# A change to a kernel

A Trainium2 kernel in raw Bass. Each change is traced through the code before it is run; then its result is given, and at the end why.

## The inputs

From the reference program:

~~~python
kernel_name = 'mk_gnn_preln_d1_gnn_r8_5d2c8e'
~~~

The reference program's inputs, by name, type and shape:

~~~text
x: float32 [6250, 256]
src: int32 [200000]
dst: int32 [200000]
edge_weight: float32 [200000]
L0_gnn_wq: float32 [256, 256]
L0_gnn_bq: float32 [256]
L0_gnn_wk: float32 [256, 256]
L0_gnn_bk: float32 [256]
L0_gnn_wv: float32 [256, 256]
L0_gnn_bv: float32 [256]
L0_gnn_ws: float32 [256, 256]
L0_gnn_bs: float32 [256]
L0_gnn_we: float32 [1, 1]
L0_gnn_be: float32 [1]
L0_gnn_g1: float32 [256]
L0_gnn_b1: float32 [256]
L0_gnn_g2: float32 [256]
L0_gnn_b2: float32 [256]
L0_gnn_w_ff1: float32 [256, 512]
L0_gnn_b_ff1: float32 [512]
L0_gnn_w_ff2: float32 [512, 256]
L0_gnn_b_ff2: float32 [256]
~~~

## The kernel

This version passes the check below. Parts that the changes do not touch are left out, as marked.

~~~python
from contextlib import ExitStack
import concourse.bass as bass
from concourse import mybir
F32 = mybir.dt.float32
BF16 = mybir.dt.bfloat16
I32 = mybir.dt.int32
I16 = mybir.dt.int16
ALU = mybir.AluOpType
ACT = mybir.ActivationFunctionType
AX_X = mybir.AxisListType.X
P = 128
J = 4
C = P * J
U = 8
HALF = 4
S = 8
G = 8
WC = G // 2
LEAD = 4
CHUNK_BITS = 15
CHUNKS = 1 << CHUNK_BITS
# ... lines 22 to 27 left out
def gnn_layer(nc, x, src, dst, edge_weight, wq, bq, wk, bk, wv, bv, ws, bs, we, be, g1, b1, g2, b2,
# ... lines 29 to 37 left out
    B = ceil_div(N, P)
    NB = B + 1
    T = ceil_div(E, C)
    TP = ceil_div(T, G) * G
    NW = TP // G
    EP = TP * C
    R = EP // P
    RG = ceil_div(R, P)
    FULL_R, LEFT = E // P, E % P
    FULL_G = FULL_R // P
    EDGE_P = 125
    EDGE_N = E // EDGE_P
    XG = FULL // 4
    PARTS = [(0, 4), (4, XG), (XG, 2 * XG), (2 * XG, 3 * XG), (3 * XG, B)]
    MEASURED = [XG, 17, 22, 26, 30, 34, 39, 44, B]
    NORM_AT = [2, 5, 7]
# ... lines 54 to 59 stand in the diff
    LOOPED = B * 4 // 5
    TAIL = B - LOOPED
    MOST_TRIPS = TRIPS + LOOPED + 1
    ASIDE = 6
    ROUND = CHUNKS + TP
    assert D == 2 * P and REST > 0 and FULL % 4 == 0 and B * P < PAD_DST and (B + 1) * TP + U < CHUNKS and S == G
    assert E == EDGE_P * EDGE_N and LEFT > 0 and FULL_G == RG - 1 and NW % 2 == 1 and HEAD + LOOPED <= 512 and 2 * (NB + 1) <= P and NB < 63 and S * J == 32 and B > 32 and TP + U + HALF <= HEAD <= 500
    ctx = ExitStack()
    with ctx:
        def sb(name, shape, dt=F32):
            return ctx.enter_context(nc.sbuf_tensor(name, shape, dt))
        def sem(name):
            return ctx.enter_context(nc.semaphore(name))
# ... lines 73 to 78 left out
        ident = sb("ident", [P, P])
# ... lines 80 to 84 left out
        h_in, hT_e, u_e = (bias[:, k, :] for k in range(3))
        uT_e = u_e
# ... lines 87 to 117 left out
        banks = [ctx.enter_context(nc.psum_tensor(f"bank{k}", [P, 512], F32)) for k in range(8)]
# ... lines 119 to 121 left out
        ROWS = S * J * D1
        rows = part(ROWS).rearrange("p (u j n) -> p u j n", u=S, j=J)
# ... lines 124 to 138 left out
        below, full_chunks, full_7, steps, first_step, end_step, shift_chunks = (part(1) for _ in range(7))
# ... lines 140 to 186 left out
        ident_set, consts, pads_set = sem("ident_set"), sem("consts"), sem("pads_set")
        x_in = [sem(f"x_in{k}") for k in range(5)]
        x_rest_in, x_zero = sem("x_rest_in"), sem("x_zero")
        w_in, biases_in, ws_in = sem("w_in"), sem("biases_in"), sem("ws_in")
        list_in, src_in, ew_in, ends_in = sem("list_in"), sem("src_in"), sem("ew_in"), sem("ends_in")
        src_cast, tab_turned, tab_copied = sem("src_cast"), sem("tab_turned"), sem("tab_copied")
        wT_ready, wT_copied, wqk_ready, wqk_copied = sem("wT_ready"), sem("wT_copied"), sem("wqk_ready"), sem("wqk_copied")
        bias_link, biases_split = sem("bias_link"), sem("biases_split")
        stats_done, ln_link, var_done, std_done, rstd_done, ln_done = (sem(n) for n in ("stats_done", "ln_link", "var_done", "std_done", "rstd_done", "ln_done"))
        h_done, h_done_by_pool, scaled, hT_ready, hT_copied = (sem(n) for n in ("h_done", "h_done_by_pool", "scaled", "hT_ready", "hT_copied"))
        h_out = [sem(f"h_out{k}") for k in range(5)]
        q_ready, hi_done, rest_done, mid_done, lo_done = (sem(n) for n in ("q_ready", "hi_done", "rest_done", "mid_done", "lo_done"))
        identity_added = sem("identity_added")
        rows_in = [[sem(f"rows_in{u}_{j}") for j in range(J)] for u in range(S)]
        plan_consts, dst_cast, dst_out, falls_done, ends_compared, chunks_counted, steps_known, sums_known, marked, counts_ready, rows_copied, free_ready, plan_done = (
            sem(n) for n in ("plan_consts", "dst_cast", "dst_out", "falls_done", "ends_compared", "chunks_counted", "steps_known", "sums_known", "marked",
                             "counts_ready", "rows_copied", "free_ready", "plan_done"))
        plan = sem("plan")
        idx_set, dst_in = sem("idx_set"), sem("dst_in")
# ... lines 206 to 216 left out
        def layer_variance(dve, turn, first, end):
            blocks = slice(first, end)
            m, v, t = mean[:, blocks], rstd[:, blocks], tmp[:, blocks]
            dve.wait_ge(stats_done, turn + 1)
# ... lines 221 to 223 left out
            dve.wait_ge(ln_link, 2 * turn + 2)
            nc.vector.scalar_tensor_tensor(out=t, in0=t, scalar=0.25, in1=t, op0=ALU.mult, op1=ALU.mult).then_inc(ln_link, 1)
            dve.wait_ge(ln_link, 2 * turn + 3)
            nc.vector.scalar_tensor_tensor(out=v, in0=v, scalar=1.0 / D, in1=t, op0=ALU.mult, op1=ALU.add).then_inc(var_done, 1)
        def layer_deviation(act, turn, first, end):
            act.wait_ge(var_done, turn + 1)
            nc.scalar.activation(tmp[:, first:end], rstd[:, first:end], ACT.Sqrt, bias=eps[:, 0:1]).then_inc(std_done, 1)
        def layer_factors(dve, turn, first, end):
            blocks = slice(first, end)
            dve.wait_ge(std_done, turn + 1)
            nc.vector.reciprocal(rstd[:, blocks], tmp[:, blocks]).then_inc(rstd_done, 1)
            dve.wait_ge(rstd_done, turn + 1)
# ... lines 236 to 243 left out
        outside = part(C, BF16)[:, 0:2 * C].rearrange("p (k n) -> p k n", k=2)
        probs_odd = part(C).rearrange("p (j n) -> p j n", j=J)
        probs = [probs_even, probs_odd]
        small_at = [0]
        def small(n):
            small_at[0] += n
            assert small_at[0] <= NB
            return mean[:, small_at[0] - n:small_at[0]]
        dots, score = (small(2 * J).rearrange("p (k j) -> p k j", k=2) for _ in range(2))
        old_max = small(2)
        new_max = small(1)
        decay = small(4)
        R_AT = D1 + 1
# ... lines 257 to 262 stand in the diff
        spread, max_read, masked_done, max_kept = (sem(n) for n in ("spread", "max_read", "masked_done", "max_kept"))
        exp_done, turned, probs_done, summed, added = (sem(n) for n in ("exp_done", "turned", "probs_done", "summed", "added"))
        FIRST_PAIRS = [(lo_done, B - 31 + 5 * pair // 2) for pair in range(13)] + [(scored, 1), (masked_done, 1), (masked_done, 2)]
        def not_below_zero(eng, loaded, min_val, max_val):
            mask = (1 << max_val.bit_length()) - 1
            return eng.snap(eng.to_reg(eng.snap(loaded) & mask), min_val=min_val, max_val=max_val)
        def counts(eng):
            regs = [eng.alloc_register(n) for n in ("trips", "last_trips", "rounds")]
            eng.load(regs, n_trips[0:1, 0:3])
            n = not_below_zero(eng, regs[0], NW, MOST_TRIPS)
            m = eng.snap(regs[1], min_val=0, max_val=1)
            return n, m, not_below_zero(eng, regs[2], 1, B)
        def trips(eng, body):
            n, m, rounds = counts(eng)
            with eng.Fori(0, rounds) as r:
                with eng.Fori(0, n) as i:
                    body(r, i, U)
            with eng.If_lt(eng.to_reg(n), eng.to_reg(n + m)):
                body(0, n, HALF)
        def table_place(eng, reg, i):
            eng.reg_alu(reg, eng.to_reg(i * U), TRIPS * U, ALU.min)
            return eng.snap(reg, min_val=0, max_val=TRIPS * U)
        def block_of(eng, step):
            return eng.snap(eng.to_reg(step >> CHUNK_BITS), min_val=0, max_val=B)
        def chunk_of(eng, step):
            return eng.snap(eng.to_reg(step & (CHUNKS - 1)), min_val=0, max_val=CHUNKS - 1)
        def slot_of(eng, step):
            return eng.snap(eng.to_reg(step & (S - 1)), min_val=0, max_val=S - 1)
        with nc.Block() as block:
            @block.sync
            def _(sp):
# ... lines 294 to 300 left out
                def by_row(t, v, done):
                    sp.dma_start(t[:, 0:FULL_G, :], v[0:FULL_G * P * P].rearrange("(g r n) -> r g n", g=FULL_G, r=P)).then_inc(done, 16)
                    sp.dma_start(t[0:FULL_R - FULL_G * P, FULL_G, :], v[FULL_G * P * P:FULL_R * P].rearrange("(r n) -> r n", n=P)).then_inc(done, 16)
                    sp.dma_start(t[FULL_R - FULL_G * P:FULL_R - FULL_G * P + 1, FULL_G, 0:LEFT], v[FULL_R * P:E].rearrange("(a n) -> a n", a=1)).then_inc(done, 16)
# ... lines 305 to 323 left out
                n, m, rounds = counts(sp)
                regs = [sp.alloc_register(f"free_after{u}") for u in range(G)]
                sp.sem_inc(slot_free, LEAD)
# ... lines 327 to 331 left out
                with sp.Fori(0, rounds) as r:
                    with sp.Fori(0, NW) as i:
                        sp.load(regs, free_tab[0:1, bass.ds(i * G + LEAD, G)])
                        trip = sp.snap(sp.to_reg(r * NW + i), min_val=0, max_val=B * NW)
                        landed = sp.to_reg(trip * 16 + 16)
                        for u in range(G):
# ... lines 338 to 340 left out
                            sp.sem_inc(chunk_landed, 1)
                            used_up = sp.to_reg(not_below_zero(sp, regs[u], 1, T + B + S + 1) + r * TP)
                            sp.wait_ge(dst_out, 2 * 16)
                            sp.wait_ge(summed, used_up)
                            sp.sem_inc(slot_free, 1)
                            if u % WC == 0:
                                window = trip * 2 + (u // WC + 1)
                                before, marks = sp.to_reg(window * 16), sp.to_reg(not_below_zero(sp, regs[u + WC - 1], 1, T + B + S + 1) + r * TP)
                                half = (u // WC + 1) % 2 * WC * C
# ... lines 350 to 353 left out
                                sp.dma_start(dst_of[:, half:half + WC * C],
                                             dst_short[0:1, bass.ds((i * 2 + (u // WC + 1)) % (2 * NW) * (WC * C), WC * C)].to_broadcast((P, WC * C))).then_inc(dst_in, 16)
                sp.sem_inc(chunk_landed, 2)
                last = sp.to_reg(rounds * (2 * 16 * NW) + 16)
                sp.wait_ge(late_in, 5 * 16)
                sp.wait_ge(dst_in, last)
                all_turns = sp.alloc_register("all_turns")
                sp.load(all_turns, n_trips[0:1, 3:4])
                all_back = sp.to_reg(not_below_zero(sp, all_turns, NW, B * NW) * 16 + 16)
                sp.wait_ge(late_in, 5 * 16)
                sp.wait_ge(h_back, all_back)
            @block.gpsimd
            def _(pool):
                g = nc.gpsimd
                pool.memset(ident[:], 0.0).then_inc(ident_set, 1)
                pool.wait_ge(ident_set, 1)
                pool.affine_select(out=ident[:], in_=ident[:], compare_op=ALU.not_equal, fill=1.0, base=0,
# ... lines 371 to 417 left out
                for n, half in enumerate((BY_POOL[0:4], BY_POOL[4:8], BY_POOL[8:12])):
                    pool.wait_ge(ln_done, 5 if half[0] >= PARTS[4][0] else 4)
                    for b in half:
# ... lines 421 to 423 left out
                    g.tensor_scalar(acc[:, half[0]:half[-1] + 1, 0:D], acc[:, half[0]:half[-1] + 1, 0:D], 0.0, None, ALU.max).then_inc(h_done_by_pool, 4)
# ... lines 425 to 431 left out
                for c in range(DC):
                    last = g.tensor_tensor(ws_sb[:, c, c * P:(c + 1) * P], ws_sb[:, c, c * P:(c + 1) * P], ident[:], ALU.add)
                last.then_inc(identity_added, 1)
# ... lines 435 to 443 left out
                n, m, rounds = counts(pool)
                def gather(first, half, u):
                    chunk = pool.to_reg(first + (u + 1))
                    pool.wait_ge(dst_out, 2 * 16)
                    pool.wait_ge(slot_free, chunk)
                    for j in range(J):
                        pool.indirect_dma_start(rows[:, u, j, 0:D], None, h_rows, bass.IndirectOffsetOnAxis(idx[:, half, u * J + j:u * J + j + 1], 0)).then_inc(rows_in[u][j], 16)
                def next_idx(half, first):
                    nc.gpsimd.tensor_copy(idx[:, half, :], idx_all[:, first]).then_inc(idx_set, 1)
                pairs = pool.snap(pool.to_reg((rounds * NW - 1) >> 1), min_val=(NW - 1) // 2, max_val=(B * NW - 1) // 2)
                with pool.Fori(0, pairs) as i:
                    for half in (1, 0):
                        chunks = pool.snap(pool.to_reg(i * 2 + (2 - half)), min_val=1, max_val=B * NW)
                        first, ready = pool.snap(pool.to_reg(chunks * G), min_val=G, max_val=B * TP), pool.to_reg(chunks + 1)
                        pool.wait_ge(dst_out, 2 * 16)
                        pool.wait_ge(idx_set, ready)
                        for u in range(G):
                            gather(first, half, u)
                            if u == G - 2:
                                next_idx(1 - half, bass.ds(((chunks + 1) % NW) * (G * J), G * J))
            @block.scalar
            def _(act):
# ... lines 466 to 494 left out
                def second_part(b):
                    act.wait_ge(rest_done, b + 1)
# ... lines 497 to 502 left out
                def edge_terms(first, n, bank, done):
                    nc.scalar.activation(ew_all[:, first:first + n], banks[bank][:, 0:n], ACT.Identity, bias=wb[:, 1:2], scale=wb[:, 0:1]).then_inc(done, 1)
# ... lines 505 to 531 left out
                def prepare(s, k):
                    act.wait_ge(onehot_done, s + (S + 1))
# ... lines 534 to 539 left out
                act.dma_start(h_in, h_rows[0:P, :]).then_inc(h_back, 16)
                prepare(0, 0)
                prepare(1, 1)
                next_block = act.alloc_register("next_block")
                block_now = act.alloc_register("block_now")
                block_next = act.alloc_register("block_next")
                last_seen = act.alloc_register("last_seen")
                place_in_table = act.alloc_register("place_in_table")
                act.reg_mov(next_block, 0)
                act.reg_mov(block_now, NB)
                def choose_next(r, i):
                    at = table_place(act, place_in_table, i)
                    act.load([last_seen], steps_tab[0:1, bass.ds(at + (U - 2), 1)])
                    done = block_of(act, act.snap(last_seen, min_val=0, max_val=(B + 1) * CHUNKS) + r * ROUND)
                    act.reg_alu(last_seen, act.to_reg(done), LOOPED, ALU.min)
                    act.reg_add(block_next, next_block, 1)
                    act.reg_alu(last_seen, last_seen, block_next, ALU.min)
                    act.reg_sub(block_next, last_seen, block_next)
                    act.reg_alu(block_next, block_next, 63, ALU.bitwise_and)
                    act.reg_alu(block_next, block_next, next_block, ALU.bitwise_or)
                    act.reg_alu(block_next, block_next, NB, ALU.min)
# ... lines 561 to 570 stand in the diff
                    act.dma_start(h_in, h_rows[bass.ds(b % B * P, P), :]).then_inc(h_back, 16)
                def trip(r, i, steps):
                    first = act.snap(act.to_reg(r * TP + i * U), min_val=0, max_val=B * TP)
                    for u in range(steps):
                        s, k = first + u, u % 2
                        act.wait_ge(masked_done, s + 1)
                        nc.scalar.activation(decay[:, u % 4:u % 4 + 1], old_max[:, k:k + 1], ACT.Exp, bias=new_max, scale=-1.0)
                        nc.scalar.activation(probsT[:, k, :], masked[:, k, :], ACT.Exp, bias=new_max, scale=-1.0).then_inc(exp_done, 1)
                        prepare(s + 2, k)
# ... lines 580 to 599 stand in the diff
                        if steps == U and u == 7:
                            act.reg_mov(block_now, block_next)
                act.wait_ge(plan_done, 1)
                trips(act, trip)
            @block.vector
            def _(dve):
                nc.vector.memset(q_bias3, 0.0)
                nc.vector.memset(s_bias3, 0.0)
                nc.vector.memset(acc[:, FULL:NB, :], 0.0).then_inc(x_zero, 1)
                nc.vector.memset(acc[:, 0:FULL, D:D1], 0.0)
                nc.vector.memset(acc[:, NB, 0:D], 0.0)
                nc.vector.memset(acc[:, NB, D:D1], BIG)
# ... lines 612 to 641 left out
                def third_part(b):
                    dve.wait_ge(mid_done, b + 1)
                    nc.vector.tensor_tensor(q3[:, b, 2, 0:D1], q_rest[:, b % 2, :], q3[:, b, 1, 0:D1], ALU.subtract).then_inc(lo_done, 1)
                def what_is_left(b):
                    if b >= 2:
                        dve.wait_ge(lo_done, b - 1)
                    dve.wait_ge(hi_done, b + 1)
                    nc.vector.tensor_tensor(q_rest[:, b % 2, :], banks[2 + b % 4][:, 0:D1], q3[:, b, 0, 0:D1], ALU.subtract).then_inc(rest_done, 1)
                def source_columns(first, n, bank):
                    nc.vector.tensor_copy(idx_all[:, first:first + n], banks[bank][:, 0:n])
                def row(t):
                    return t[0:1, :]
                AHEAD = U + HALF
                regs = [dve.alloc_register(f"step{u}") for u in range(AHEAD)]
                held = [dve.alloc_register(f"block_of_step_before{k}") for k in (2, 1)]
                steps_done = dve.alloc_register("steps_done")
                dve.reg_mov(held[0], B)
                dve.reg_mov(held[1], B)
                dve.reg_mov(steps_done, 0)
                def place_of_mark(step):
                    there = dve.to_reg((step & (CHUNKS - WC)) * (16 // WC) + 16)
                    at = dve.snap(dve.to_reg((step & (G - 1)) * C), min_val=0, max_val=(G - 1) * C)
# ... lines 664 to 672 left out
                def mark_first_steps():
# ... lines 674 to 680 left out
                    ahead[:] = [dve.snap(v, min_val=0, max_val=(B + 1) * CHUNKS) for v in regs[0:4]]
                    blocks[:] = [block_of(dve, v) for v in ahead]
                    dve.sem_inc(added, 1)
                    dve.sem_inc(max_kept, 1)
                    dve.sem_inc(onehot_done, S)
# ... lines 686 to 688 left out
                for b in range(B):
                    if b >= 3:
                        third_part(b - 3)
# ... lines 692 to 712 left out
                    if b == PLAN + 6:
# ... lines 714 to 718 left out
                        nc.vector.tensor_tensor(steps, begun, full_chunks, ALU.subtract)
                        nc.vector.tensor_scalar(full_7, full_chunks, float(S - 1), None, ALU.add).then_inc(plan, 1)
                        dve.wait_ge(plan, 2)
                        nc.vector.tensor_tensor(steps, steps, is_block, ALU.mult).then_inc(steps_known, 1)
                    if b == PLAN + 9:
                        dve.wait_ge(sums_known, 1)
                        nc.vector.tensor_copy(end_step, summed_steps)
                        nc.vector.tensor_tensor(first_step, summed_steps, steps, ALU.subtract)
# ... lines 727 to 730 left out
                        nc.vector.tensor_scalar(chunk_left, chunk_left, steps, None, ALU.min).then_inc(plan, 1)
                        nc.vector.tensor_scalar(lead_i, end_step, float(U + 1), None, ALU.add).then_inc(plan, 1)
                        dve.wait_ge(plan, 5)
                        nc.vector.tensor_scalar(lead_i, lead_i, U.bit_length() - 1, None, ALU.arith_shift_right).then_inc(plan, 1)
# ... lines 735 to 739 left out
                    if b == PLAN + 13:
# ... lines 741 to 765 left out
                        nc.vector.tensor_scalar(trips_f[0:1, :], trips_f[0:1, :], -float(NW), is_sorted[0:1, 0:1], ALU.add, ALU.mult)
                        nc.vector.tensor_scalar(n_trips[:, 1:2], last_f[0:1, :], is_sorted[0:1, 0:1], None, ALU.mult)
                        nc.vector.tensor_scalar(rounds_f[0:1, :], is_sorted[0:1, :], float((1 - B) * NW), float(B * NW), ALU.mult, ALU.add)
# ... lines 769 to 771 left out
                        nc.vector.tensor_scalar(n_trips[:, 0:1], trips_f[0:1, :], float(NW), None, ALU.add).then_inc(plan, 1)
                    if b == PLAN + 17:
# ... lines 774 to 776 left out
                        dve.wait_ge(plan, 15)
                        nc.vector.scalar_tensor_tensor(out=free_row[0:1, 0:most], in0=srow[0:1, 0:most], scalar=float(S), in1=free_row[0:1, 0:most], op0=ALU.is_ge, op1=ALU.add).then_inc(plan, 1)
                        dve.wait_ge(plan, 16)
                        nc.vector.tensor_scalar(free_row[0:1, 0:most], free_row[0:1, 0:most], float(S - 2), is_sorted[0:1, 0:1], ALU.add, ALU.mult).then_inc(plan, 1)
                        dve.wait_ge(plan, 17)
                        nc.vector.scalar_tensor_tensor(out=free_tab[0:1, :], in0=free_row[0:1, 0:most], scalar=2.0, in1=srow[0:1, 0:most], op0=ALU.add, op1=ALU.add).then_inc(plan_done, 1)
                    if b == PLAN + 2:
                        dve.wait_ge(biases_split, 1)
                        nc.vector.memset(rows[:, :, :, D:D1], 1.0).then_inc(ones_set, 1)
                    if b == MARKED_AT:
                        mark_first_steps()
# ... lines 788 to 794 stand in the diff
                    column = dve.snap(dve.to_reg((chunk - r * TP) * J), min_val=0, max_val=R + J)
                    there = dve.to_reg(chunk + 1)
                    dve.wait_ge(chunk_landed, there)
                    for half in range(2):
                        dve.wait_ge(q_edges[half], count)
                        for j in (2 * half, 2 * half + 1):
                            last = nc.vector.scalar_tensor_tensor(out=products[j][:, 0:D1], in0=banks[j][:, 0:D1], scalar=SCALE, in1=rows[:, bass.ds(slot, 1), j, :],
                                                                  op0=ALU.mult, op1=ALU.mult, accum_out=dots[:, k, j:j + 1])
                        last.then_inc(dotted[half], 1)
                    if meanwhile:
                        meanwhile()
                    dve.wait_ge(dotted[1], count)
                    nc.vector.tensor_tensor(score[:, k, :], dots[:, k, :], ew_all[:, bass.ds(column, J)], ALU.add).then_inc(scored, 1)
                def add_sums(after, u, b):
                    dve.wait_ge(summed, after + S)
# ... lines 810 to 823 stand in the diff
                    dve.load(regs, steps_tab[0:1, bass.ds(table_place(dve, place_in_table, i), AHEAD)])
                def trip(r, i, steps):
                    first = dve.snap(dve.to_reg(r * TP + i * U), min_val=0, max_val=B * TP)
                    blocks = {}
                    def step_at(v):
                        return dve.snap(v, min_val=0, max_val=(B + 1) * CHUNKS) + r * ROUND
                    def block_at(u):
                        if u not in blocks:
                            blocks[u] = block_of(dve, step_at(regs[u]))
                        return blocks[u]
                    for u in range(steps):
                        s, k = first + u, u % 2
                        step = dve.to_reg(s + 1)
                        to_next = u == U - 1
                        place, prepared = {}, dve.to_reg(s + 3)
                        def meanwhile():
                            if to_next:
                                load_steps(i + 1)
                            else:
                                place[0] = place_of_mark(step_at(regs[u + 4]))
                                block_at(u)
                                block_at(u + 1)
                        dve.wait_ge(ones_set, 1)
                        dve.wait_ge(spread, step)
                        dve.wait_ge(max_read, step)
                        nc.vector.tensor_tensor_reduce(out=masked[:, k, :], in0=banks[4][:], in1=outside[:, k, :], scale=-1.0, scalar=old_max[:, k:k + 1],
# ... lines 850 to 856 stand in the diff
                        here = block_at(u)
                        if steps == U and u == 0:
                            dve.wait_ge(floor_done, floor_at)
                            nc.vector.reciprocal(inv_e, floor_e).then_inc(inv_done, 1)
                        dve.wait_ge(masked_done, step)
                        nc.vector.tensor_scalar(neg_max[:, bass.ds(here, 1)], new_max, 0.0, None, ALU.add).then_inc(max_kept, 1)
                        if to_next:
                            place[0] = place_of_mark(step_at(regs[u + 4 - U]))
                            blocks[u + 1] = block_of(dve, step_at(regs[u + 1 - U]))
                        blocks[u + 4] = place[0][2]
# ... lines 867 to 879 stand in the diff
                        trip(r, i, U)
                with dve.If_lt(dve.to_reg(n), dve.to_reg(n + m)):
                    trip(0, n, HALF)
                for u in range(2):
# ... lines 884 to 889 stand in the diff
                    w = wq_sb if k < DC else wk_sb
                    c = k % DC
                    for r in range(DC):
                        last = nc.tensor.transpose(banks[k][:, r * P:(r + 1) * P], w[:, r, c * P:(c + 1) * P], ident[:])
                    last.then_inc(wT_ready, 1)
                pe.wait_ge(wT_copied, 2 * DC)
                pe.wait_ge(biases_in, 3 * 16)
                for r in range(DC):
                    for c in range(DC):
                        last = nc.tensor.matmul(banks[4 + r][:, 0:D1], wqT[:, c, r * P:(r + 1) * P], wkT[:, c, :], start=(c == 0), stop=(c == DC - 1))
                    last.then_inc(wqk_ready, 1)
# ... lines 901 to 905 left out
                def transpose_h(b):
# ... lines 907 to 909 left out
                    for c in range(DC):
                        last = nc.tensor.transpose(banks[b % 2][:, c * P:(c + 1) * P], acc[:, b, c * P:(c + 1) * P], ident[:])
                    last.then_inc(hT_ready, 1)
                def project(b):
                    q = banks[2 + b % 4][:, 0:D1]
                    copied(b)
                    if b >= 4:
                        pe.wait_ge(rest_done, b - 3)
# ... lines 918 to 921 left out
                def by_edge(t, first, end):
                    for g in range(first, end):
                        last = nc.tensor.transpose(banks[6 + g // 4 % 2][:, g % 4 * P:(g % 4 + 1) * P], t[:, g, :], ident[:])
# ... lines 925 to 929 left out
                for b in range(B):
# ... lines 931 to 954 left out
                    if b == PLAN + 8:
                        pe.wait_ge(steps_known, 1)
                        nc.tensor.matmul(summed_steps, tri, steps, start=True, stop=True)
                        nc.tensor.matmul(total[0:1], steps, ones[:, 0:1], start=True, stop=True).then_inc(sums_known, 1)
                    if b == PLAN + 12:
                        pe.wait_ge(marked, 1)
                        nc.tensor.matmul(block_of_step, is_block, block_ended, start=True, stop=True)
                        nc.tensor.matmul(chunk_of_step, shift_chunks, in_block, start=True, stop=True)
                        nc.tensor.matmul(lead_row, lead_f, ident[:, 0:LOOPED], start=True, stop=True)
                        pe.wait_ge(falls_done, 2)
                        nc.tensor.matmul(bad[0:1], falls[0:EDGE_P], ones[0:EDGE_P, 0:1], start=True, stop=True).then_inc(counts_ready, 1)
                    if b == PLAN + 16:
                        pe.wait_ge(rows_copied, 1)
                        nc.tensor.matmul(steps_before, ones[:, 0:1], chunk_left[:, 0:TP + LEAD], start=True, stop=True).then_inc(free_ready, 1)
# ... lines 969 to 974 stand in the diff
                def expand_q(k, half, b):
                    for j in (2 * half, 2 * half + 1):
                        for c in range(3):
                            last = nc.tensor.matmul(banks[j][:, 0:D1], onehot[:, k, j, :], q3[:, bass.ds(b, 1), c, 0:D1], start=(c == 0), stop=(c == 2))
                    last.then_inc(q_edges[half], 1)
                def spread_scores(k):
                    for j in range(J):
                        last = nc.tensor.transpose(banks[4][:, j * P:(j + 1) * P], score[:, k, j:j + 1].broadcast_to([P, P]), ident[:])
                    last.then_inc(spread, 1)
                def turn_h(turn, aside, c):
                    if c == 0:
                        pe.wait_ge(h_back, turn * 16 + 16)
                        pe.wait_ge(side_copied, aside + ASIDE)
                    nc.tensor.transpose(banks[7 - c][:, R_AT:R_AT + P], h_in[:, c * P:(c + 1) * P], ident[:]).then_inc(side_ready, 1)
                def turn_u(turn, aside, c):
                    if c == 0:
                        pe.wait_ge(weighed, turn + 1)
                    pe.wait_ge(side_copied, aside + (ASIDE + 1 + c))
                    nc.tensor.transpose(banks[7 - c][:, R_AT:R_AT + P], u_e[:, c * P:(c + 1) * P], ident[:]).then_inc(side_ready, 1)
                def project_both(aside, n):
                    y = banks[6 + n][:, R_AT:R_AT + P]
                    if n == 0:
                        pe.wait_ge(late_in, 5 * 16)
                        pe.wait_ge(side_copied, aside + (ASIDE + 4))
                    nc.tensor.matmul(y, onesb_rows, s_bias3[:, n * P:(n + 1) * P], start=True, stop=False)
                    for c in range(DC):
                        nc.tensor.matmul(y, hT_e[:, c * P:(c + 1) * P], ws_sb[:, c, n * P:(n + 1) * P], start=False, stop=False)
                    for c in range(DC):
                        last = nc.tensor.matmul(y, uT_e[:, c * P:(c + 1) * P], wv_e[:, c, n * P:(n + 1) * P], start=False, stop=(c == DC - 1))
                    last.then_inc(side_ready, 1)
                def turn_probs(k):
                    for j in range(J):
                        last = nc.tensor.transpose(banks[5][:, j * P:(j + 1) * P], probsT[:, k, j * P:(j + 1) * P], ident[:])
                    last.then_inc(turned, 1)
                def sum_rows(k, half, slot):
                    for j in (2 * half, 2 * half + 1):
                        last = nc.tensor.matmul(banks[6 + k][:, 0:D1], probs[k][:, j, :], rows[:, bass.ds(slot, 1), j, :], start=(j == 2), stop=(j == 1))
                    if half == 0:
                        last.then_inc(summed, 1)
# ... lines 1014 to 1028 stand in the diff
                expand_q(1, 0, ahead[1])
                pe.wait_ge(dotted[1], 1)
                expand_q(1, 1, ahead[1])
                pe.wait_ge(scored, 1)
                spread_scores(0)
                pe.wait_ge(onehot_done, S + 3)
                pe.wait_ge(dotted[0], 2)
# ... lines 1036 to 1042 stand in the diff
                    turn = pe.snap(pe.to_reg(r * NW + i), min_val=0, max_val=B * NW)
                    aside = pe.snap(pe.to_reg(turn * ASIDE), min_val=0, max_val=B * NW * ASIDE)
                    first = pe.snap(pe.to_reg(r * TP + i * U), min_val=0, max_val=B * TP)
                    step_of = [pe.snap(v, min_val=0, max_val=(B + 1) * CHUNKS) + r * ROUND for v in regs[0:steps + 3]]
                    slot = pe.snap(slot_before, min_val=0, max_val=S - 1)
                    for u in range(steps):
                        s, k = first + u, u % 2
                        b = block_of(pe, step_of[u + 3])
# ... lines 1051 to 1056 stand in the diff
                        turn_probs(k)
                        pe.wait_ge(onehot_done, s + (S + 4))
                        pe.wait_ge(dotted[0], s + 3)
                        expand_q(1 - k, 0, b)
                        pe.wait_ge(dotted[1], s + 3)
                        expand_q(1 - k, 1, b)
                        sum_rows(1 - k, 0, slot)
                        slot = slot_of(pe, step_of[u])
                        if steps == U and u in (0, 1):
                            turn_h(turn, aside, u)
                        if steps == U and u in (2, 3):
                            turn_u(turn, aside, u - 2)
                        if steps == U and u in (5, 6):
# ... lines 1070 to 1078 stand in the diff
                sum_rows(1, 1, slot)
                sum_rows(1, 0, slot)
        RING = 8
        X_GROUPS = 3
        SOON = 20
        FIRST_NORMS = [(0, SOON), (SOON, B)]
        LAST_NORMS = [*((k, k + 8) for k in range(0, 40, 8)), (40, 44), (44, 47), (47, B)]
        TURN_FIRST = len(PARTS)
        TURN_LAST = TURN_FIRST + len(FIRST_NORMS)
        used[0] = 0
        inv_sum = part(NB)
# ... lines 1090 to 1104 left out
        sums_inv, sums_ready = sem("sums_inv"), sem("sums_ready")
        r_back = [sem(f"r_back{k}") for k in range(RING)]
# ... lines 1107 to 1110 left out
        late_bias_in, g2_in, ff_in = sem("late_bias_in"), sem("g2_in"), sem("ff_in")
        u_done, uT_ready, uT_copied, o_ready, y_done = (sem(n) for n in ("u_done", "uT_ready", "uT_copied", "o_ready", "y_done"))
        unit_done, g1_done, y_ready, yT_ready, yT_copied, ff1_ready, gelu_done, ff2_ready, z_done = (
            sem(n) for n in ("unit_done", "g1_done", "y_ready", "yT_ready", "yT_copied", "ff1_ready", "gelu_done", "ff2_ready", "z_done"))
        b1_bff2_done = sem("b1_bff2_done")
        z_unit_done, g2_done, x_b2_done, o_done = (sem(n) for n in ("z_unit_done", "g2_done", "x_b2_done", "o_done"))
# ... lines 1117 to 1135 left out
        with nc.Block() as block:
            @block.sync
            def _(sp):
# ... lines 1139 to 1150 left out
                for to, v in ((b1_bff2, b1), (row_of["b_ff2"], b_ff2), (row_of["g1"], g1), (row_of["b2"], b2)):
                    sp.dma_start(to, every(v)).then_inc(late_bias_in, 16)
# ... lines 1153 to 1169 left out
            def _(act):
# ... lines 1171 to 1177 left out
                def normalise(to, b):
                    return nc.scalar.activation(to, acc[:, b, 0:D], ACT.Identity, bias=nmr[:, b:b + 1], scale=rstd[:, b:b + 1])
# ... lines 1180 to 1250 left out
            def _(dve):
# ... lines 1252 to 1273 left out
                def measure(b, done, norms):
                    dve.wait_ge(done, b + 1)
# ... lines 1276 to 1339 left out
            def _(pe):
                def turn_both(t):
# ... lines 1342 to 1344 left out
                    for c in range(DC):
                        nc.tensor.transpose(banks[tail_bank(t)][:, c * P:(c + 1) * P], unit[:, t % 2, c * P:(c + 1) * P], ident[:])
                    pe.wait_ge(r_back[t % RING], t // RING * 16 + 16)
                    for c in range(DC):
                        last = nc.tensor.transpose(banks[tail_bank(t)][:, D + c * P:D + (c + 1) * P], r_in[:, t % RING, c * P:(c + 1) * P], ident[:])
# ... lines 1350 to 1361 left out
                def turn_y(b):
                    pe.wait_ge(unit_done, b + 1)
                    for c in range(DC):
                        last = nc.tensor.transpose(banks[place(b)][:, c * P:(c + 1) * P], unit[:, unit_place(b), c * P:(c + 1) * P], ident[:])
                    last.then_inc(yT_ready, 1)
                for k in range(14):
                    nc.tensor.transpose(banks[7][:, k % 4 * P:(k % 4 + 1) * P], ident[:], ident[:])
# ... lines 1369 to 1412 left out
~~~

## The check

Each version is built for the chip and then run in the instruction-level simulator with its race detector on. The run must end, and the outputs must be finite and agree with the reference within bounds. A version can fail by a data race, a semaphore race, a deadlock, NaN or inf, wrong values, a read of memory that it has not written, or a refusal by the build. The simulator fills memory that was never written with NaN and refuses most reads of bytes that still belong to an earlier tile.

## Change 1, to the kernel above

~~~diff
--- before.py
+++ after.py
@@ -54,6 +54,7 @@
     BY_POOL = [*range(28, 36), *range(FULL - 4, FULL)]
     PLAN = 16
     MARKED_AT = 40
+    EARLY = 3
     HEAD = ceil_div(T + B, U) * U + 2 * U
     TRIPS = ceil_div(T + B, U)
     TG = ceil_div(T, P)
@@ -257,6 +258,7 @@
         ones_set, sums_set = sem("ones_set"), sem("sums_set")
         late_in = sem("late_in")
         h_back, floor_done, inv_done, weighed, side_ready, side_copied = (sem(n) for n in ("h_back", "floor_done", "inv_done", "weighed", "side_ready", "side_copied"))
+        may_write = sem("may_write")
         slot_free, chunk_landed = sem("slot_free"), sem("chunk_landed")
         onehot_done, outside_done, scored = sem("onehot_done"), sem("outside_done"), sem("scored")
         q_edges, dotted = ([sem(f"{name}_half{half}") for half in range(2)] for name in ("q_edges", "dotted"))
@@ -561,10 +563,14 @@
                     act.reg_mov(next_block, last_seen)
                 def weigh_e(b):
                     nc.scalar.activation(u_e, acc[:, bass.ds(b, 1), 0:D].rearrange("p a d -> p (a d)"), ACT.Copy, scale=inv_e[:, bass.ds(b, 1)]).then_inc(weighed, 1)
-                def copy_aside(turn, n, to, bank):
+                def copy_aside(turn, s, n, to, bank):
                     act.wait_ge(side_ready, turn * ASIDE + n)
+                    act.wait_ge(added, s + 2)
                     nc.scalar.copy(to, banks[bank][:, R_AT:R_AT + P]).then_inc(side_copied, 1)
-                def copy_y(b, n):
+                def copy_y(turn, s, done, b, n):
+                    act.wait_ge(side_ready, turn * ASIDE + done)
+                    act.wait_ge(added, s + 2)
+                    act.sem_inc(may_write, 1)
                     nc.scalar.copy(acc[:, bass.ds(b, 1), n * P:(n + 1) * P].rearrange("p a d -> p (a d)"), banks[6 + n][:, R_AT:R_AT + P]).then_inc(side_copied, 1)
                 def load_h_of_next():
                     b = act.snap(block_next, min_val=0, max_val=NB)
@@ -580,20 +586,18 @@
                         if steps == U and u == 0:
                             turn = act.snap(act.to_reg(r * NW + i), min_val=0, max_val=B * NW)
                             here = act.snap(block_now, min_val=0, max_val=NB)
-                        if steps == U and u in (1, 2):
-                            copy_aside(turn, u, hT_e[:, (u - 1) * P:u * P], 6 + u % 2)
-                        if steps == U and u in (3, 4):
-                            copy_aside(turn, u, uT_e[:, (u - 3) * P:(u - 2) * P], 6 + u % 2)
                         if steps == U and u == 1:
                             act.wait_ge(inv_done, turn + 1)
-                        if steps == U and u in (6, 7):
-                            act.wait_ge(side_ready, turn * ASIDE + (u - 1))
                         act.wait_ge(turned, s + 1)
                         nc.scalar.copy(probs[k][:].rearrange("p j n -> p (j n)"), banks[5][:]).then_inc(probs_done, 1)
                         if steps == U and u == 1:
                             weigh_e(here)
+                        if steps == U and u in (1, 2):
+                            copy_aside(turn, s, u, hT_e[:, (u - 1) * P:u * P], 6 + u % 2)
+                        if steps == U and u in (3, 4):
+                            copy_aside(turn, s, u, uT_e[:, (u - 3) * P:(u - 2) * P], 6 + u % 2)
                         if steps == U and u in (6, 7):
-                            copy_y(here, u % 2)
+                            copy_y(turn, s, u - 1, here, u % 2)
                         if steps == U and u == 2:
                             choose_next(r, i)
                             load_h_of_next()
@@ -788,7 +792,6 @@
                 third_part(B - 3)
                 what_is_left(B - 1)
                 third_part(B - 2)
-                third_part(B - 1)
                 def edge_scores(step, r, count, k, meanwhile=None):
                     chunk = chunk_of(dve, step)
                     slot = slot_of(dve, step)
@@ -810,14 +813,17 @@
                     dve.wait_ge(added, after + 1)
                     a = acc[:, bass.ds(b, 1), :]
                     nc.vector.scalar_tensor_tensor(out=a, in0=a, scalar=decay[:, u % 4:u % 4 + 1], in1=banks[6 + u % 2][:, 0:D1], op0=ALU.mult, op1=ALU.add).then_inc(added, 1)
-                dve.wait_ge(lo_done, B)
-                nc.vector.memset(probs[1], 0.0).then_inc(probs_done, 1)
+                loop_counts = counts(dve)
+                dve.wait_ge(lo_done, B - 1)
                 edge_scores(ahead[0], 0, 1, 0)
+                third_part(B - 1)
                 dve.wait_ge(outside_done, 1)
                 mark(place_of_mark(ahead[2]), 0)
                 edge_scores(ahead[1], 0, 2, 1)
                 dve.wait_ge(outside_done, 2)
                 mark(place_of_mark(ahead[3]), 1)
+                dve.wait_ge(lo_done, B)
+                nc.vector.memset(probs[1], 0.0).then_inc(probs_done, 1)
                 dve.wait_ge(sums_set, 2)
                 place_in_table = dve.alloc_register("place_in_table")
                 def load_steps(i):
@@ -850,7 +856,7 @@
                                                        op0=ALU.add, op1=ALU.min, accum_out=new_max).then_inc(masked_done, 1)
                         if steps == U and u == 0:
                             turn = dve.snap(dve.to_reg(r * NW + i), min_val=0, max_val=B * NW)
-                            floor_at, aside = dve.to_reg(turn + 1), dve.snap(dve.to_reg(turn * ASIDE), min_val=0, max_val=B * NW * ASIDE)
+                            floor_at = dve.to_reg(turn + 1)
                             dve.wait_ge(added, step)
                             nc.vector.tensor_scalar(floor_e, acc[:, 0:NB + 1, D], 1e-12, None, ALU.max).then_inc(floor_done, 1)
                         edge_scores(step_at(regs[u + 2]), r, prepared, k, meanwhile)
@@ -867,13 +873,11 @@
                         dve.wait_ge(outside_done, prepared)
                         mark(place[0], k)
                         read_max(s + 1, 1 - k, block_at(u + 1))
-                        if steps == U and u in (1, 2, 3, 4, 6, 7):
-                            dve.wait_ge(side_copied, dve.to_reg(aside + (ASIDE + u - u // 6)))
                         add_sums(s, u + 2, dve.snap(held[u], min_val=0, max_val=B) if u < 2 else blocks[u - 2])
                     dve.reg_mov(held[0], dve.to_reg(blocks[steps - 2]))
                     dve.reg_mov(held[1], dve.to_reg(blocks[steps - 1]))
                     dve.reg_mov(steps_done, dve.to_reg(first + steps))
-                n, m, rounds = counts(dve)
+                n, m, rounds = loop_counts
                 with dve.Fori(0, rounds) as r:
                     dve.load(regs, steps_tab[0:1, 0:AHEAD])
                     with dve.Fori(0, n) as i:
@@ -884,6 +888,8 @@
                     add_sums(dve.snap(steps_done, min_val=0, max_val=B * TP) + u, u + 2, dve.snap(held[u], min_val=0, max_val=B))
             @block.tensor
             def _(pe):
+                pe.sem_inc(summed, S)
+                pe.sem_inc(side_copied, ASIDE)
                 pe.wait_ge(ident_set, 2)
                 pe.wait_ge(w_in, 2 * 16)
                 for k in range(2 * DC):
@@ -969,6 +975,7 @@
                 regs = [pe.alloc_register(f"step{u}") for u in range(U + 3)]
                 slot_before = pe.alloc_register("slot_of_step_before")
                 steps_done = pe.alloc_register("steps_done")
+                aside_done = pe.alloc_register("aside_done")
                 def keep_busy(unused, times):
                     for k in range(times):
                         nc.tensor.transpose(unused[:, k % 4 * P:(k % 4 + 1) * P], ident[:], ident[:])
@@ -1014,15 +1021,13 @@
                 pe.wait_ge(plan_done, 1)
                 pe.load(regs[0:3], steps_tab[0:1, 0:3])
                 ahead = [block_of(pe, pe.snap(v, min_val=0, max_val=(B + 1) * CHUNKS)) for v in regs[0:3]]
-                pe.sem_inc(summed, S)
-                pe.sem_inc(side_copied, ASIDE)
                 pe.reg_mov(slot_before, 0)
                 pe.reg_mov(steps_done, 0)
                 pe.wait_ge(identity_added, 1)
-                keep_busy(banks[0], 10)
-                pe.wait_ge(lo_done, B)
+                pe.wait_ge(lo_done, EARLY)
                 pe.wait_ge(onehot_done, S + 1)
                 expand_q(0, 0, ahead[0])
+                pe.wait_ge(rest_done, B)
                 expand_q(0, 1, ahead[0])
                 pe.wait_ge(onehot_done, S + 2)
                 pe.wait_ge(dotted[0], 1)
@@ -1036,7 +1041,8 @@
                 expand_q(0, 0, ahead[2])
                 pe.wait_ge(dotted[1], 2)
                 expand_q(0, 1, ahead[2])
-                keep_busy(banks[5], 14)
+                keep_busy(banks[5], 6)
+                pe.wait_ge(lo_done, B)
                 place_in_table = pe.alloc_register("place_in_table")
                 def trip(r, i, steps):
                     pe.load(regs[0:steps + 3], steps_tab[0:1, bass.ds(table_place(pe, place_in_table, i), steps + 3)])
@@ -1051,6 +1057,8 @@
                         pe.wait_ge(masked_done, s + 1)
                         pe.wait_ge(scored, s + 2)
                         spread_scores(1 - k)
+                        if u in (0, 2, 3, 4, 5, 7):
+                            pe.wait_ge(side_copied, aside + (ASIDE + (0, 0, 1, 2, 3, 4, 0, 5)[u]))
                         pe.wait_ge(probs_done, s + 1)
                         sum_rows(1 - k, 1, slot)
                         pe.wait_ge(exp_done, s + 1)
@@ -1070,9 +1078,12 @@
                             project_both(aside, u - 5)
                     pe.reg_mov(slot_before, pe.to_reg(slot))
                     pe.reg_mov(steps_done, pe.to_reg(first + steps))
+                    pe.reg_mov(aside_done, pe.to_reg(aside + (2 * ASIDE if steps == U else ASIDE)))
                 trips(pe, trip)
                 all_steps = pe.to_reg(pe.snap(steps_done, min_val=0, max_val=B * TP) + 1)
                 pe.wait_ge(probs_done, all_steps)
+                pe.wait_ge(identity_added, 1)
+                pe.wait_ge(side_copied, pe.snap(aside_done, min_val=ASIDE, max_val=(B * NW + 1) * ASIDE))
                 pe.wait_ge(identity_added, 1)
                 pe.wait_ge(added, all_steps)
                 slot = pe.snap(slot_before, min_val=0, max_val=S - 1)
~~~

### Trace

1. Hunks in order.
- `EARLY = 3`: a constant for a `lo_done` wait.
- `may_write`: a new semaphore.
- `copy_aside` and `copy_y` gain `s` and waits on `added`; `copy_y` also takes `done` and increments `may_write`. They touch banks 6 and 7, `hT_e`, `uT_e` and `acc`.
- ACT trip: the aside copies move behind the `probs` copy.
- DVE prologue: `third_part(B - 1)` and `memset(probs[1])` move later, and `counts(dve)` moves earlier.
- DVE trip: `aside` and the wait on `side_copied` before `add_sums` go.
- PE: the initial `sem_inc` on `summed` and `side_copied` move to the top. `aside_done` is new. The first `expand_q` starts at `lo_done >= EARLY`, then `rest_done >= B`, and `keep_busy` shrinks.
- PE trip: new `side_copied` waits for u in (0, 2, 3, 4, 5, 7), and a final wait after `trips`.

2. Early start. `expand_q(0, 0, ahead[0])` writes banks 0 and 1 and reads `q3` at block `ahead[0]`. `lo_done >= 3` covers blocks 0 to 2. For a first step in block 0 that is enough; the table's contents are in left-out lines. Half 1 writes banks 2 and 3, which `what_is_left` reads; `pe.wait_ge(rest_done, B)` closes that reuse. Later expansions also read early blocks if the list is sorted.

3. Can the prologue block? DVE passes `what_is_left(B - 1)`, giving `rest_done` B, and `third_part(B - 2)`, giving `lo_done` B-1. `edge_scores(ahead[0])` needs both halves of `q_edges`, which PE issues without the last `lo_done`. `third_part(B - 1)` then brings it to B, and PE asks for B only after its third expansion. That expansion needs `dotted` 2, which DVE supplies independently. No cycle. Whether `products` shares bytes with `q_rest[:, (B - 1) % 2]`, now live longer, stands in left-out lines. `memset(probs[1])` sits behind `lo_done >= B`, and the PE consumer waits on `probs_done`.

4. The bank 6/7 schedule in a full trip, turn 0. PE at u=0 sums into bank 7, then `turn_h` writes bank 7 from column `R_AT` = 258. ACT at u=1 copies bank 7. PE at u=1 uses bank 6. PE at u=2 sums into bank 7 and now waits `side_copied >= 0 + 6 + 1`; the seed is 6 and the u=1 copy makes 7. At u=3 the value is 8 for the u=2 copy of bank 6; at u=4 it is 9 for bank 7; at u=5 it is 10 for bank 6. `copy_y` at u=6 makes 11, awaited at u=7, and the one at u=7 makes 12, awaited at u=0 of turn 1 as 6+6. All six ACT reads are finished before PE reuses their bank.

5. ACT against DVE in those banks. At step s, DVE's `add_sums(s, ...)` raises `added` to s+2 (it starts at 1). ACT waits for `added >= s + 2` before its read, and DVE reads that bank next at s+2, after PE step s+1's `summed`, itself behind `side_copied`. That pair is ordered both ways. Progress also holds: DVE's add at s needs `summed` only from PE step s-1, and the `outside_done` before it comes from ACT's `prepare`, ahead of the new wait.

6. PE side write against DVE read. PE step 0 raises `summed` to S+1 in `sum_rows(1 - k, 0, slot)` and then issues `turn_h` into bank 7. DVE `add_sums(1, ...)` waits for `summed >= 1 + S` and reads bank 7. The removed wait used to put this read behind the copy and therefore behind the transpose. Does another wait do it? `spread` and `q_edges` for DVE step 1 are both incremented before those sums; `outside_done` comes from ACT's `prepare`, ahead of its copy. The printed lines give no order. The columns, 0:257 and 258:386, are disjoint, so no value changes. On the chip the PSUM page makes a simultaneous TensorE write and VectorE read of one bank and quadrant an error. In time the side write tends to finish first: DVE still has its masked reduce and four dot products before the add. A possible fault, dependent on overlap or on bank-wide checking.

7. The middle trip with a general turn t: `aside` = 6t, the seed is 6, and 6t copies came earlier. The waits become 6t+6, 6t+7 and so on, matching step 4. Across rounds `turn = r * NW + i` continues only where n equals NW; with one sorted round r is 0. That is consistent with ACT's own count.

8. The half trip. `trips` runs `body(0, n, HALF)` when m = 1, with HALF = 4, so u covers 0 to 3. PE has `aside` = 6n, and all copies so far leave `side_copied` at 6 + 6n. At u=0 the wait is for 6n+6, which passes. At u=2 the line is `if u in (0, 2, 3, 4, 5, 7):` with no `steps == U`, so PE waits for 6n + 6 + 1 = 6n+7.

9. Who could supply 6n+7? Every increment of `side_copied` is in `copy_aside` and `copy_y`, called only under `steps == U`, besides the PE seed. PE also issues no `turn_h` in the half trip. Nothing arrives. The removed DVE wait did carry `steps == U`. PE stops before `sum_rows` and `expand_q` of u=2, DVE then lacks `q_edges`, and ACT and DVE stop too. `aside_done` for HALF is `aside + ASIDE` = 6n+6, which confirms that no copy is expected there.

10. Does m = 1 occur? `n_trips[:, 1:2]` is `last_f` times `is_sorted`; `last_f` and the edge list are left out. A sorted list whose step count leaves a short remainder takes this path. A dedicated half trip suggests that the measured input uses it, but the printed lines do not prove it.

11. Remaining places. The final PE wait with `aside_done` after full trips only is 6(n-1)+12 = 6n+6, which is met. `may_write` has no waiter and blocks nothing. `weigh_e` still follows `inv_done`. `copy_y` writes `acc` in the finished block `here`, and its `added` wait adds ordering only. The `summed` seed at PE's top still precedes its first use in DVE.

12. Weighing. The half trip's wait for 6n+7 can never be met and hangs whenever m = 1. The unordered PE write and DVE read in banks 6 and 7 would be met earlier, but touches disjoint bytes and is unlikely to overlap in time. If m = 0 and the bank sharing goes unreported, the version passes. The forecast is a hang in the last, half-length trip.

Verdict before the run: it deadlocks (chance of passing: 32 in 100).

### Result

The version failed with a data race.

~~~text
PsumBankConflict: PSUM bank conflict (core 0): DVE READ(bank7) and the earlier PE WRITE(bank7) both use PSUM bank 7, partitions 0-31, and nothing orders them: the earlier instruction is PE instruction #371 and engine DVE is only synchronized with PE instructions through #370.
Prior Instruction I-4700 :  PE Matmult wait:S[side_copied]>=R[PE_tmp_4614] out=[dt.float32@bank7_set+258:[[512, 128], [1, 128]]] in=[dt.float32@ident_set:[[128, 128], [1, 128]], dt.float32@bias_set:[[1536, 128], [1, 128]]] start_tensor_calc=True stop_tensor_calc=True is_transpose=True tile_size=(128, 128) tile_position=(0, 0)  update:S[side_ready]++1
Current Instruction I-2667 : DVE TensorScalarPtr out=[dt.float32@acc_set:R[DVE_tmp_2665][[13107, 128], [1, 257]]] in=[dt.float32@acc_set:R[DVE_tmp_2665][[13107, 128], [1, 257]], dt.float32@mean_set+22:[[50, 128], [1, 1]], dt.float32@bank7_set:[[512, 128], [1, 257]]] op0=AluOpType.mult reverse0=False op1=AluOpType.add reverse1=False apply_transpose=False is_tensor_scalar_addr=False is_scalar_tensor_tensor=True is_tensor_tensor_scan=False negate_second_output=False  update:S[added]++1
~~~

## Trying a fix

Step 6 found it: PE #371 is `turn_h` writing bank 7 from column 258; DVE I-2667 is `add_sums`, synchronized through #370. Before each such add DVE needs `side_ready`, not the late `side_copied`, counting all six side writes. Steps 8 and 9's half-trip wait is mended too.

~~~diff
--- before.py
+++ after.py
@@ -857,5 +857,5 @@
                         if steps == U and u == 0:
                             turn = dve.snap(dve.to_reg(r * NW + i), min_val=0, max_val=B * NW)
-                            floor_at = dve.to_reg(turn + 1)
+                            floor_at, aside = dve.to_reg(turn + 1), dve.snap(dve.to_reg(turn * ASIDE), min_val=0, max_val=B * NW * ASIDE)
                             dve.wait_ge(added, step)
                             nc.vector.tensor_scalar(floor_e, acc[:, 0:NB + 1, D], 1e-12, None, ALU.max).then_inc(floor_done, 1)
@@ -874,4 +874,6 @@
                         mark(place[0], k)
                         read_max(s + 1, 1 - k, block_at(u + 1))
+                        if steps == U and u in (1, 2, 3, 4, 6, 7):
+                            dve.wait_ge(side_ready, dve.to_reg(aside + (u - u // 6)))
                         add_sums(s, u + 2, dve.snap(held[u], min_val=0, max_val=B) if u < 2 else blocks[u - 2])
                     dve.reg_mov(held[0], dve.to_reg(blocks[steps - 2]))
@@ -1058,5 +1060,5 @@
                         pe.wait_ge(scored, s + 2)
                         spread_scores(1 - k)
-                        if u in (0, 2, 3, 4, 5, 7):
+                        if u == 0 or (steps == U and u in (2, 3, 4, 5, 7)):
                             pe.wait_ge(side_copied, aside + (ASIDE + (0, 0, 1, 2, 3, 4, 0, 5)[u]))
                         pe.wait_ge(probs_done, s + 1)
~~~

Counts 6t+1 to 6t+6 put every side write before the DVE read of its bank; ACT still reads after `added`, and PE reuses the bank after `side_copied`. Each awaited side write is issued one PE step before the add, so no cycle appears. The half trip keeps only its reachable wait, 6n+6. The remaining risk is a prologue fault in left-out lines or an order that the removed wait also supplied; a pass is more likely. Chance of passing: 84 in 100.

The patched version passed the check.

The pass confirms that the `side_ready` waits cure the reported conflict in the simulator; the patched version was not run on a chip. They give up the overlap of the DVE add with the side write into its bank, while ACT's copies stay after the add. The half-trip edit also belongs in the code, but no run tested it alone, and no result shows m = 1.

## Why change 1 failed

The rule is in the Trainium skill's page "PSUM — Partial Sum Buffer": accesses of two engines to one bank and quadrant must be kept apart, even at disjoint columns. Before the change, DVE's wait on `side_copied` protected the read, because ACT copied only after `side_ready`. A chip is exposed: when the accesses overlap, the page gives `PSUM_COLLISION` and mostly wrong read data.

The trace in hindsight. Step 6 found the exact pair and found no wait between them, then discounted it: "In time the side write tends to finish first". No wait enforces that timing. The transpose stands behind `pe.wait_ge(h_back, turn * 16 + 16)`, a DMA completion, so it can be late. Disjoint columns do not help under the bank rule cited in the same step.

Step 12 then ranked this pair below the hang, although it is unordered in the first full trip and the hang needs m = 1, which step 10 left open.

The arithmetic of steps 8 and 9 holds: `side_copied` is 6n+6 and PE waits for 6n+7. The patched version removes that wait from the half trip. The failing run ended at the race, and the passing run had the wait already removed, so neither settles whether the checked input takes the half trip.

To carry over. When a consumer's wait is removed and a later same-bank write on the producer's queue signals a different semaphore, check that the consumer's remaining wait covers that last write, or that the write itself waits for the consumer's read. Disjoint columns or expected timing do not order a PSUM bank.
